# A change to a kernel

A Trainium2 kernel in raw Bass. Each change is traced through the code before it is run; then its result is given, and at the end why.

## The inputs

From the reference program:

~~~python
kernel_name = 'mk_decoder_preln_d2_seqx_r4_7cd703'
~~~

The reference program's inputs, by name, type and shape:

~~~text
x: float32 [16, 100, 256]
ctx_1024: float32 [16, 361, 256]
mask_BxSxS2_bk1: bool [16, 100, 361]
L0_attn_w_in: float32 [128, 256]
L0_attn_w_out: float32 [256, 128]
L0_attn_w_gate: float32 [256, 256]
L0_attn_b_gate: float32 [256]
L0_attn_log_decay: float32 [64]
L0_attn_frequency: float32 [64]
L0_attn_coupling: float32 [4, 16, 16]
L0_attn_w_mlp1: float32 [1024, 256]
L0_attn_b_mlp1: float32 [1024]
L0_attn_w_mlp2: float32 [256, 1024]
L0_attn_b_mlp2: float32 [256]
L0_attn_ln1_g: float32 [256]
L0_attn_ln1_b: float32 [256]
L0_attn_ln2_g: float32 [256]
L0_attn_ln2_b: float32 [256]
L0_xattn_Wq: float32 [256, 256]
L0_xattn_bq: float32 [256]
L0_xattn_Wk: float32 [256, 256]
L0_xattn_bk: float32 [256]
L0_xattn_Wv: float32 [256, 256]
L0_xattn_bv: float32 [256]
L0_xattn_Wo: float32 [256, 256]
L0_xattn_bo: float32 [256]
L0_ffn_group_centroids: float32 [8, 256]
L0_ffn_expert_centroids: float32 [32, 256]
L0_ffn_bias: float32 [32]
L0_ffn_wg: float32 [32, 256, 512]
L0_ffn_wu: float32 [32, 256, 512]
L0_ffn_wd: float32 [32, 512, 256]
L0_ffn_sg: float32 [256, 512]
L0_ffn_su: float32 [256, 512]
L0_ffn_sd: float32 [512, 256]
L1_attn_Wq: float32 [256, 256]
L1_attn_bq: float32 [256]
L1_attn_Wk: float32 [256, 256]
L1_attn_bk: float32 [256]
L1_attn_Wv: float32 [256, 256]
L1_attn_bv: float32 [256]
L1_attn_Wo: float32 [256, 256]
L1_attn_bo: float32 [256]
L1_xattn_Wq: float32 [256, 256]
L1_xattn_bq: float32 [256]
L1_xattn_Wk: float32 [256, 256]
L1_xattn_bk: float32 [256]
L1_xattn_Wv: float32 [256, 256]
L1_xattn_bv: float32 [256]
L1_xattn_Wo: float32 [256, 256]
L1_xattn_bo: float32 [256]
L1_ffn_gate_w: float32 [8, 256]
L1_ffn_gate_b: float32 [8]
L1_ffn_expert_bias: float32 [8]
L1_ffn_w1: float32 [8, 256, 1024]
L1_ffn_b1: float32 [8, 1024]
L1_ffn_w2: float32 [8, 1024, 256]
L1_ffn_b2: float32 [8, 256]
~~~

## The kernel

This version passes the check below. Parts that the changes do not touch are left out, as marked.

~~~python
from contextlib import contextmanager
import numpy as np
import concourse.bass as bass
from concourse import mybir
from concourse.alu_op_type import AluOpType as ALU
F32 = mybir.dt.float32
BF16 = mybir.dt.bfloat16
I32 = mybir.dt.int32
U32 = mybir.dt.uint32
U8 = mybir.dt.uint8
ACT = mybir.ActivationFunctionType
AX = mybir.AxisListType
P = 128
B, T, D = 16, 100, 256
G = 4
NG = B // G
GT = G * T
S2 = 361
H, DH = 16, 16
# ... lines 20 to 66 left out
BWIDTHS = [("ident_b", P), ("tile_diag", G * T), ("head_sel", H), ("before", T), ("ones_b", T)]
# ... lines 68 to 94 left out
def host_layout(inp):
# ... lines 96 to 99 left out
    def row(v):
        return np.broadcast_to(v[None, :], (P, v.shape[0]))
# ... lines 102 to 107 left out
    w_in_t = inp["L0_attn_w_in"].T
    bd = np.zeros((P, P), np.float32)
    for part in range(2):
        for h in range(4):
            at = part * NSTATE + 16 * h
            bd[at:at + 16, at:at + 16] = inp["L0_attn_coupling"][h]
    t = np.arange(T)
    keep = np.ones(T, np.float32)
    keep[[CHUNK - 1, T - 1]] = 0.0
    cos, sin = rope_tables()
    a = {
        "ident": np.eye(P, dtype=np.float32),
        "chunk_keep": np.tile(row(keep), (1, G)),
        "tidx": row(np.arange(CHUNK, dtype=np.float32)),
        "rot_sign": np.repeat(np.array([-1.0, 1.0], np.float32), NSTATE)[:, None],
        "freq": np.tile(inp["L0_attn_frequency"], 2)[:, None],
        "log_decay": np.tile(inp["L0_attn_log_decay"], 2)[:, None],
        "w_in": k_major(w_in_t), "w_in_swap": k_major(w_in_t[:, swap]),
        "w_gate": k_major(inp["L0_attn_w_gate"].T), "w_out": inp["L0_attn_w_out"].T,
        "coupling": bd, "coupling_swap": bd[:, swap],
        "ln1_g": col(inp["L0_attn_ln1_g"]), "ln1_b": col(inp["L0_attn_ln1_b"]),
        "ln2_g": col(inp["L0_attn_ln2_g"]), "ln2_b": col(inp["L0_attn_ln2_b"]),
        "b_gate_row": row(inp["L0_attn_b_gate"]),
        "w_mlp1": k_major(inp["L0_attn_w_mlp1"].T), "b_mlp1": col(inp["L0_attn_b_mlp1"]),
        "w_mlp2": k_major(inp["L0_attn_w_mlp2"].T), "b_mlp2_row": row(inp["L0_attn_b_mlp2"]),
        "rope_cos": cos, "rope_sin": sin,
        "centroids": rows_to(np.concatenate([inp["L0_ffn_expert_centroids"],
                                             inp["L0_ffn_group_centroids"]]), D),
        "f0_bias_row": row(inp["L0_ffn_bias"]),
        "f0_sg": k_major(inp["L0_ffn_sg"]), "f0_su": k_major(inp["L0_ffn_su"]),
        "f0_sd": k_major(inp["L0_ffn_sd"]), "iota_e": row(np.arange(E0, dtype=np.float32)),
        "f1_gate_w": k_major(inp["L1_ffn_gate_w"].T), "f1_gate_b_row": row(inp["L1_ffn_gate_b"]),
        "f1_ebias_row": row(inp["L1_ffn_expert_bias"]),
# ... lines 141 to 147 left out
    for x, name in (("x0", "L0_xattn"), ("x1", "L1_xattn")):
        for m in "qkvo":
            w, b = inp[f"{name}_W{m}"].T, inp[f"{name}_b{m}"]
# ... lines 151 to 155 left out
    for m in "qkvo":
        w, b = inp[f"L1_attn_W{m}"], inp[f"L1_attn_b{m}"]
# ... lines 158 to 167 left out
    bf = mybir.dt.np(BF16)
    big = np.zeros((P, G, T), np.float32)
    big[t, :, t] = 1.0
    head_sel = np.zeros((P, H), np.float32)
    for part in range(2):
        head_sel[SHIFT_ROW + part * H + np.arange(H), np.arange(H)] = 1.0
    before = np.zeros((P, T), np.float32)
    before[:T] = (t[:, None] < t[None, :])
    c = {"ident_b": np.eye(P), "tile_diag": big.reshape(P, -1), "head_sel": head_sel,
         "before": before, "ones_b": np.ones((P, T))}
    consts = np.concatenate([np.asarray(c[n], np.float32) for n, _ in BWIDTHS], axis=1).astype(bf)
    ctx = inp["ctx_1024"]
    return {
# ... lines 181 to 186 stand in the diff
        "wu": inp["L0_ffn_wu"].reshape(E0, KD, P, HID).transpose(0, 2, 1, 3),
        "wd": inp["L0_ffn_wd"].reshape(E0, HID // P, P, D).transpose(0, 2, 1, 3),
        "w1": inp["L1_ffn_w1"].reshape(E1, KD, P, FF).transpose(0, 2, 1, 3),
        "b1": inp["L1_ffn_b1"].reshape(E1, FF // P, P).transpose(0, 2, 1),
        "w2": inp["L1_ffn_w2"].reshape(E1, FF // P, P, D).transpose(0, 2, 1, 3),
        "b2": inp["L1_ffn_b2"],
    }
class Program:
    def __init__(self, nc, ins, out):
        self.nc = nc
        self.ins = ins
        self.out = out
        def dram(name, shape, dt=F32):
# ... lines 200 to 202 left out
        self.k_stack = [dram("k_stack_0", [B, 6, P, 2, S2], BF16), dram("k_stack_1", [2, 6, P, B, T], BF16),
                        dram("k_stack_2", [B, 6, P, 2, S2], BF16)]
# ... lines 205 to 245 left out
    def sbuf(name, shape, dt=F32):
        cm = nc.sbuf_tensor(f"{label}_{name}", shape, dt)
        cms.append(cm)
        return cm.__enter__()
# ... lines 250 to 258 left out
def stage_setup(prog):
    nc = prog.nc
    with stage(nc, "setup") as (sem, sbuf, psum):
# ... lines 262 to 275 left out
        with nc.Block() as block:
# ... lines 277 to 283 left out
            def _(v):
# ... lines 285 to 304 left out
                for table, by_pos in ((prog.rot_cos, halfa), (prog.rot_sin, sn)):
                    view = table[:].rearrange("p (g t) -> p g t", g=G)
                    for at in (0, CHUNK):
                        width = min(CHUNK, T - at)
                        step(nc.vector.tensor_copy(
                            view[:, :, at:at + width],
                            by_pos[:, 0:width].unsqueeze(1).broadcast_to([P, G, width])))
# ... lines 312 to 352 left out
def stage_mixer(prog):
# ... lines 354 to 359 left out
    with stage(nc, "mixer") as (sem, sbuf, psum):
        x_in = sem("x_in")
# ... lines 362 to 373 left out
        g_base = sem("g_base")
# ... lines 375 to 402 left out
        ctx = [sbuf(f"ctx{s}", [P, KD, S2]) for s in range(2)]
        full = [sbuf(f"full{l}", [P, KD, S2]) for l in range(2)]
        rest = [sbuf(f"rest{l}", [P, KD, S2]) for l in range(2)]
        part = [sbuf(f"part{s}", [P, 3, KD, S2], BF16) for s in range(4)]
# ... lines 407 to 410 left out
        def earlier(engine, semaphore, n, per=1):
            if not (isinstance(n, int) and n == 1):
                engine.wait_ge(semaphore, n * per - per)
        def wait_unit(engine, semaphore, n, u, back=0):
            if not (isinstance(n, int) and n * UNITS + (u + 1 - UNITS - back) <= 0):
                engine.wait_ge(semaphore, n * UNITS + (u + 1 - UNITS - back))
        def run(engine, front, step):
            front(1)
            step(1, 2)
            with engine.Fori(2, NG) as i:
                step(i, i + 1)
            step(NG, None)
        def group(dram, n):
            return dram[bass.ds((n - 1) * G, G)].rearrange("g t d -> t g d")
        with nc.Block() as block:
            @block.sync
            def _(sp):
                def front(n):
                    earlier(sp, x_free, n)
                    sp.dma_start(xg[:], group(x_dram, n)).then_inc(x_in, 16)
# ... lines 431 to 452 left out
            def _(ve):
# ... lines 454 to 462 left out
                def moments(k, src, n):
# ... lines 464 to 467 left out
                    ve.sem_inc(v_apart, 1)
# ... lines 469 to 479 left out
                def front(n, between=None):
                    earlier(ve, pe_x2t, n)
                    ve.wait_ge(x_in, n * 16)
# ... lines 483 to 491 left out
                def step(n, n_next):
# ... lines 493 to 552 left out
                    ve.wait_ge(g_base, n)
# ... lines 554 to 561 left out
            def _(g):
# ... lines 563 to 569 left out
                def next_ctx(n, n_next, j):
                    if n_next is not None or j + 2 < G:
                        wait_unit(g, pe_key, n, 2 * j + 1)
                        g.sem_inc(g_apart, 1)
# ... lines 574 to 580 left out
                def step(n, n_next):
# ... lines 582 to 588 left out
                    nc.gpsimd.tensor_tensor(base[:], base[:],
                                            prog.w("b_mlp2_row")[0:T].unsqueeze(1).broadcast_to([T, G, D]),
                                            ALU.add).then_inc(g_base, 1)
# ... lines 592 to 650 left out
            def _(pe):
# ... lines 652 to 716 left out
                run(pe, lambda n: None, step)
def stage_queries(prog, layer):
# ... lines 719 to 725 left out
    NK = len(KINDS)
    STORED = KD * len(Q_PARTS) * 16
    with stage(nc, f"queries{layer}") as (sem, sbuf, psum):
        x_in, v_stat, g_rstd, v_norm = sem("x_in"), sem("v_stat"), sem("g_rstd"), sem("v_norm")
# ... lines 730 to 754 left out
        def earlier(engine, semaphore, n, per=1):
            if not (isinstance(n, int) and n == 1):
                engine.wait_ge(semaphore, n * per - per)
        def run(engine, front, step):
            front(1)
            step(1, 2)
            with engine.Fori(2, NG) as i:
                step(i, i + 1)
            step(NG, None)
        def group(dram, n):
            return dram[bass.ds((n - 1) * G, G)].rearrange("g t d -> t g d")
        with nc.Block() as block:
            @block.sync
            def _(sp):
                def step(n, n_next):
                    if with_keys:
                        sp.wait_ge(a_xt, n)
                        sp.wait_ge(v_xt, n)
                        for k in range(KD):
                            sp.dma_start(prog.xn_t[bass.ds((n - 1) * G, G), :, k].rearrange("g p t -> p g t"),
                                         xt[:, k, :].rearrange("p (g t) -> p g t", g=G)).then_inc(xt_stored, 16)
                    for c, (_, stack, parts) in enumerate(KINDS):
                        sp.wait_ge(v_part3[c], n)
                        for m in range(KD):
                            for k, at, end, by in parts:
                                places = stack[m, at:end:by, :, bass.ds((n - 1) * G, G)].rearrange("g p b t -> p g (b t)")
                                sp.dma_start(places, part[c][:, k, m].unsqueeze(1).broadcast_to(places.shape)
                                             ).then_inc(stored[c], 16)
                with sp.Fori(1, NG + 1) as i:
                    sp.dma_start(xg[:, bass.ds((i - 1) * G, G), :], group(x_dram, i)).then_inc(x_in, 16)
                    sp.wait_ge(x_in, i * 16)
                    sp.sem_inc(landed, 1)
                run(sp, lambda n: None, step)
# ... lines 788 to 792 left out
            def _(ve):
                def x_of(n, j):
                    return xg[:, bass.ds(n * G + (j - G), 1), :].rearrange("t b d -> t (b d)")
                def moments(n):
                    ve.wait_ge(x_in, n * 16)
                    ve.sem_inc(v_apart, 1)
# ... lines 799 to 802 left out
                    ve.sem_inc(v_apart, 1)
# ... lines 804 to 819 left out
                def biased(n, c):
# ... lines 821 to 823 left out
                    for m in range(KD):
# ... lines 825 to 828 left out
                        for rot, (dst, table) in enumerate(((full[c], "rope_cos"), (turned[c], "rope_sin"))):
                            bias = prog.w(f"{name}_b{kind}" + ("_rot" if rot else ""))[:, m:m + 1]
                            ins = nc.vector.scalar_tensor_tensor(
                                dst[:, m, :].rearrange("p (g t) -> p g t", g=G),
                                banks_of(c, rot, m).rearrange("p (g t) -> p g t", g=G), bias,
                                prog.w(table).unsqueeze(1).broadcast_to([P, G, T]), ALU.add, ALU.mult)
# ... lines 835 to 869 left out
                run(ve, front, step)
# ... lines 871 to 878 left out
            def _(act):
# ... lines 880 to 894 left out
                run(act, turn, step)
            @block.tensor
            def _(pe):
# ... lines 898 to 920 left out
                run(pe, turn, step)
def stage_attention(prog, layer):
    nc = prog.nc
    name = ("x0", "s", "x1")[layer]
    masked = layer == 2
    NK = (S2, T, S2)[layer]
    x_dram, out_dram = prog.x[(1, 3, 4)[layer]], prog.x[(2, 4, 5)[layer]]
    v_src = prog.xn_t if layer == 1 else prog.ins["ctx_t"]
    NKT = -(-NK // P)
    KEYS = [(k * P, min(P, NK - k * P)) for k in range(NKT)]
    WIDE_Q, WIDE_K = (T, NK) if layer == 1 else (P, P)
    Q_SPAN = -(-((H // 2 - 1) * T + WIDE_Q) // 32) * 32
    K_SPAN = -(-((H // 2 - 1) * NK + NKT * WIDE_K) // 32) * 32
    M_SPAN = NKT * P
    HB = min(512 // NK, 4)
    NU = H // (2 * HB)
    NQ = H // G
    NPU = NQ * NKT
    HH = H // 2
    at_unit = {-(-(u + 1) * (NPU - (NKT > 1)) // NU) - 1: u for u in range(NU)}
    if NKT > 1:
        LAST_AV, SHIFT_B, ROWS, TURN, OUT, SHIFT_A = 1, 2, 3, 5, 7, 9
        av_at = {3 * g + 4: g for g in range(NQ - 1)}
    else:
        LAST_AV, SHIFT_B, ROWS, TURN, OUT, SHIFT_A = 0, 0, 1, 2, 3, 3
        av_at = {g + 1: g for g in range(NQ - 1)}
    with stage(nc, f"attn{layer}") as (sem, sbuf, psum):
# ... lines 948 to 955 stand in the diff
        a_shift = [pair(f"a_shift{h}_") for h in range(2)]
        pe_val, v_val = pair("pe_val"), pair("v_val")
        pe_prob, a_prob = pair("pe_prob"), pair("a_prob")
        pe_av = pair("pe_av")
        a_acc = pair("a_acc")
        pe_rows, v_rows, pe_turn, v_turn, pe_out, v_out = (
            pair(n) for n in ("pe_rows", "v_rows", "pe_turn", "v_turn", "pe_out", "v_out"))
        v_link = [pair(f"v_link{k}_") for k in range(6)]
        stored, out_free = pair("stored"), pair("out_free")
        consts_set = sem("consts_set")
        heads_set = sem("heads_set")
        g_order = sem("g_order")
        v_apart = sem("v_apart")
        q_sb = [sbuf(f"q{s}", [P, 2, Q_SPAN], BF16) for s in range(2)]
        k_sb = [sbuf(f"k{s}", [P, 2, K_SPAN], BF16) for s in range(2)]
        src = [sbuf(f"src{s}", [P, KD, NK]) for s in range(2)]
        xin = [sbuf(f"xin{s}", [T, D]) for s in range(2)]
        base = [sbuf(f"base{s}", [T, D]) for s in range(2)]
        xo = [sbuf(f"xo{s}", [T, D]) for s in range(2)]
        val = [sbuf(f"val{s}", [P, NKT, H, 2 * DH]) for s in range(2)]
        prob = sbuf("prob", [P, 2, NKT, GT])
        nmax = [sbuf(f"nmax{s}", [T, H]) for s in range(2)]
        split = [[sbuf(f"split{h}_{s}", [T, 2, H], BF16) for s in range(2)] for h in range(2)]
        acc = sbuf("acc", [P, GT])
        rden = sbuf("rden", [T, H])
        rows = sbuf("rows", [T, H, DH])
        turned = sbuf("turned", [P, KD, T])
# ... lines 983 to 988 stand in the diff
        ps_acc = psum("ps_acc", [P, 512])
        ps_misc = psum("ps_misc", [P, 512])
        ident, ident_b = prog.w("ident"), prog.c("ident_b")
        def by_head(tile, h, n):
            return tile[:, h, 0:HH * n].rearrange("p (h n) -> p h n", h=HH)
        def seq(s, n):
            return n * 2 + (s - 2)
        def run(engine, head, step, tail):
            head(0, 1, None)
            step(0, 1, None, 1)
            with engine.Fori(1, 7) as i:
                step(1, i, i, i + 1)
                step(0, i + 1, i, i + 1)
            step(1, 7, 7, 8)
            step(0, 8, 7, 8)
            step(1, 8, 8, None)
            tail(1, 8)
        with nc.Block() as block:
            @block.sync
            def _(sp):
                def load_half(s, n, h):
                    b = seq(s, n)
                    for dst, n_cols, stack, of_context in ((q_sb[s], T, prog.q_stack[layer], False),
                                                           (k_sb[s], NK, prog.k_stack[layer], layer != 1)):
                        rows_of = (stack[bass.ds(b, 1), :, :, h].rearrange("b g (d h) n -> (b g d) h n", h=HH)
                                   if of_context else
                                   stack[h, :, :, bass.ds(b, 1)].rearrange("g (d h) b t -> (g d) h (b t)", h=HH))
                        sp.dma_start(by_head(dst, h, n_cols)[0:SHIFT_ROW], rows_of).then_inc(half_in[h][s], 16)
                def load_src(s, n):
                    sp.dma_start(src[s][:], v_src[bass.ds(seq(s, n), 1)].rearrange("b p k n -> p (b k) n")
                                 ).then_inc(src_in[s], 16)
                def load_x(s, n):
                    sp.dma_start(xin[s][:], x_dram[bass.ds(seq(s, n), 1)].rearrange("b t d -> t (b d)")
                                 ).then_inc(x_in[s], 16)
# ... lines 1023 to 1028 stand in the diff
                                 ).then_inc(stored[s], 16)
                    sp.wait_ge(stored[s], n * 16)
                    sp.sem_inc(out_free[s], 1)
                def step(s, n, n_prev, n_next, more=True):
                    if more:
# ... lines 1034 to 1039 stand in the diff
                        load_x(s, n + 1)
                        sp.wait_ge(pe_prob[s], n * NPU - NPU // 2)
                        load_half(s, n + 1, 0)
                    if n_prev is not None:
                        store(1 - s, n_prev)
                    if more:
                        sp.wait_ge(pe_prob[s], n * NPU)
                        load_half(s, n + 1, 1)
                for s in range(2):
                    sp.sem_inc(out_free[s], 1)
# ... lines 1050 to 1055 stand in the diff
                step(0, 1, None, 1)
                with sp.Fori(1, 7) as i:
                    step(1, i, i, i + 1)
                    step(0, i + 1, i, i + 1)
                step(1, 7, 7, 8)
                step(0, 8, 7, 8, more=False)
                step(1, 8, 8, None, more=False)
                store(1, 8)
            @block.tensor
            def _(pe):
                def score_unit(s, n, u, n_cur):
                    if u == 0 or u == NU // 2:
                        pe.wait_ge(half_in[2 * u // NU][s], n * 32)
                    if u >= 2:
                        pe.wait_ge(v_max[s], n * NU - NU + u - 1)
                    elif n_cur is not None:
                        pe.wait_ge(v_val[1 - s], n_cur)
                    for j in range(2):
                        for hh in range(HB):
                            h = (u * 2 + j) * HB + hh
                            out = ps_score[0:WIDE_Q, (u % 2) * 2 + j, hh * NK:(hh + 1) * NK]
                            at_q, at_k = h % HH * T, h % HH * NK
                            ins = nc.tensor.matmul(out, q_sb[s][0:SHIFT_ROW, h // HH, at_q:at_q + WIDE_Q],
                                                   k_sb[s][0:SHIFT_ROW, h // HH, at_k:at_k + NK],
                                                   start=True, stop=True)
                    ins.then_inc(pe_score[s], 1)
                def values(s, n):
                    pe.wait_ge(src_in[s], n * 16)
                    for t, (at, rows_) in enumerate(KEYS):
                        if t % 2 == 0:
                            pe.wait_ge(v_max[s], n * NU - (1 if len(KEYS) > 2 and t < 2 else 0))
# ... lines 1087 to 1093 left out
                                        split[h][s][:].rearrange("t a h -> t (a h)"), ident_b[0:T, 0:T]
                                        ).then_inc(pe_shift[h][s], 1)
                def prob_unit(s, n, k, n_prev):
                    q4, t = k // NKT, k % NKT
                    at = KEYS[t][0]
                    if k == 0 and masked:
                        pe.wait_ge(g_mask[s], n)
                    if k % (NPU // 2) == 0:
                        if isinstance(n, int):
                            pe.wait_ge(heads_set, 4)
                        pe.wait_ge(a_shift[2 * k // NPU][s], n)
                    if k >= 2:
                        pe.wait_ge(a_prob[s], n * NPU - NPU + k - 1)
# ... lines 1107 to 1113 stand in the diff
                        h = q4 * G + j
# ... lines 1115 to 1122 stand in the diff
                        pe.wait_ge(v_val[s], n)
# ... lines 1124 to 1130 stand in the diff
                                                   prob[0:rows_, q4 % 2, t, j * T:(j + 1) * T],
                                                   start=(t == 0), stop=(t == NKT - 1))
                    ins.then_inc(pe_av[s], 1)
                def to_rows(s, n):
                    pe.wait_ge(a_acc[s], n)
                    for q4 in range(NQ):
                        ins = nc.tensor.transpose(ps_misc[0:T, q4 * P:(q4 + 1) * P], acc[:, q4 * T:(q4 + 1) * T], ident)
                    ins.then_inc(pe_rows[s], 1)
                def turn(s, n):
                    pe.wait_ge(v_rows[s], n)
                    for k in range(KD):
                        ins = nc.tensor.transpose(ps_misc[:, k * T:(k + 1) * T],
                                                  rows[:].rearrange("t h d -> t (h d)")[:, k * P:(k + 1) * P],
# ... lines 1144 to 1151 left out
                def head(s, n, n_cur):
# ... lines 1153 to 1156 left out
                def step(s, n, n_prev, n_next):
                    for k in range(NPU):
                        prob_unit(s, n, k, n_prev)
                        if k == LAST_AV and n_prev is not None:
                            weigh_values(1 - s, n_prev, NQ - 1, None)
                        if k in av_at:
                            weigh_values(s, n, av_at[k], n_prev)
                        if k == SHIFT_B:
                            pe.wait_ge(a_shift[0][s], n)
                            shift_rows(s, n, 1)
                        if n_prev is not None:
                            if k == ROWS:
                                pe.wait_ge(a_shift[1][s], n)
                                to_rows(1 - s, n_prev)
                            if k == TURN:
                                turn(1 - s, n_prev)
                            if k == OUT:
                                project(1 - s, n_prev)
                        if n_next is not None:
                            if k in at_unit:
                                score_unit(1 - s, n_next, at_unit[k], n)
                            if k == SHIFT_A:
                                if n_prev is not None:
                                    pe.wait_ge(v_out[1 - s], n_prev)
# ... lines 1181 to 1185 left out
                def tail(s, n):
                    weigh_values(s, n, NQ - 1, None)
                    pe.wait_ge(v_out[1 - s], n)
                    to_rows(s, n)
                    turn(s, n)
                    project(s, n)
                pe.wait_ge(consts_set, 1)
                run(pe, head, step, tail)
            @block.scalar
            def _(act):
                def shift_rows(s, n, h):
                    act.wait_ge(pe_shift[h][s], n)
                    nc.scalar.copy(by_head(q_sb[s], h, T)[SHIFT_ROW:P],
                                   ps_misc[:].bitcast(BF16)[SHIFT_ROW:P, 0:T].unsqueeze(1).broadcast_to([32, HH, T])
                                   ).then_inc(a_shift[h][s], 1)
                def head(s, n, _):
                    shift_rows(s, n, 0)
                def step(s, n, n_prev, n_next):
                    for k in range(NPU):
                        q4, t = k // NKT, k % NKT
                        rows_ = KEYS[t][1]
                        act.wait_ge(pe_prob[s], n * NPU - NPU + k + 1)
                        if t == 0:
                            if q4 >= 2:
                                act.wait_ge(pe_av[s], n * NQ - NQ + q4 - 1)
                            elif n_prev is not None:
                                act.wait_ge(pe_av[1 - s], n_prev * NQ + q4 - 1)
                        nc.scalar.activation(prob[0:rows_, q4 % 2, t, :], ps_prob[k % 2][0:rows_, 0:GT], ACT.Exp,
                                             scale=DH ** -0.5).then_inc(a_prob[s], 1)
                        if k == LAST_AV and n_prev is not None:
                            tail(1 - s, n_prev)
                        if k == SHIFT_B:
                            shift_rows(s, n, 1)
                        if k == SHIFT_A and n_next is not None:
                            shift_rows(1 - s, n_next, 0)
                def tail(s, n):
                    act.wait_ge(pe_av[s], n * NQ)
                    nc.scalar.copy(acc[:], ps_acc[:, 0:GT]).then_inc(a_acc[s], 1)
                for s in range(2):
                    for h in range(2):
                        nc.scalar.copy(by_head(k_sb[s], h, NK)[SHIFT_ROW:P],
                                       prog.c("head_sel")[SHIFT_ROW:P, h * HH:(h + 1) * HH].unsqueeze(2)
                                       .broadcast_to([32, HH, NK])).then_inc(heads_set, 1)
                run(act, head, step, tail)
            @block.vector
            def _(ve):
                def score_unit(s, n, u):
                    ve.wait_ge(pe_score[s], n * NU - NU + u + 1)
                    if masked:
                        if u == 0:
                            ve.wait_ge(g_mask[s], n)
                        ve.sem_inc(v_apart, 1)
                        for j in range(2):
                            h = u * 2 + j
                            ins = nc.vector.tensor_tensor_reduce(
                                masked_score[:, h % HH, :], ps_score[0:T, (u % 2) * 2 + j, 0:NK], mask[s][:, 0:NK], -1.0, -FLOOR,
# ... lines 1242 to 1251 left out
                def split_shift(s, n, h):
                    here = nmax[s][:, h * HH:(h + 1) * HH]
                    ve.wait_ge(v_max[s], n * NU - NU + (h + 1) * NU // 2)
                    nc.vector.tensor_copy(split[h][s][:, 0, h * HH:(h + 1) * HH], here).then_inc(v_link[2 + h][s], 1)
                    ve.wait_ge(v_link[2 + h][s], n)
                    nc.vector.tensor_tensor(split[h][s][:, 1, h * HH:(h + 1) * HH], here,
                                            split[h][s][:, 0, h * HH:(h + 1) * HH], ALU.subtract
                                            ).then_inc(v_split[h][s], 1)
                def values(s, n):
                    for t, (_, rows_) in enumerate(KEYS):
                        ve.wait_ge(pe_val[s], n * NKT - (NKT - 1 - t))
# ... lines 1263 to 1266 left out
                def to_rows(s, n):
# ... lines 1268 to 1271 left out
                    nc.vector.tensor_tensor(rows[:], heads[:, :, 0:DH], rden[:].unsqueeze(2).broadcast_to([T, H, DH]),
# ... lines 1273 to 1277 left out
                def project(s, n):
                    ve.wait_ge(g_base[s], n)
# ... lines 1280 to 1282 left out
                def head(s, n, _):
# ... lines 1284 to 1286 left out
                def step(s, n, n_prev, n_next):
                    for k in range(NPU):
                        if n_prev is not None:
                            if k == ROWS:
                                to_rows(1 - s, n_prev)
                            if k == TURN:
                                turn(1 - s, n_prev)
                            if k == OUT:
                                project(1 - s, n_prev)
# ... lines 1296 to 1300 left out
                def tail(s, n):
                    to_rows(s, n)
                    turn(s, n)
                    project(s, n)
                for s in range(2):
                    nc.vector.memset(val[s][:, :, :, DH:DH + 1], 1.0)
                    nc.vector.memset(val[s][:, :, :, DH + 1:], 0.0)
                    if layer != 1:
                        nc.vector.memset(q_sb[s][0:SHIFT_ROW, :, HH * T:], 0.0)
                        nc.vector.memset(k_sb[s][:, :, HH * NK:], 0.0)
                    if masked:
# ... lines 1312 to 1316 left out
                run(ve, head, step, tail)
            @block.gpsimd
            def _(g):
                def set_base(s, n, before):
                    if before is not None:
                        g.wait_ge(*before)
                    if not (isinstance(n, int) and n == 1):
                        g.wait_ge(v_out[s], n - 1)
                    g.wait_ge(x_in[s], n * 16)
                    nc.gpsimd.tensor_tensor(base[s][:], xin[s][:], prog.w(f"{name}_bo_row")[0:T], ALU.add
                                            ).then_inc(g_base[s], 1)
                def set_mask(s, n, n_prev, before):
                    if before is not None:
                        g.wait_ge(*before)
                    if n_prev is not None:
                        g.wait_ge(pe_prob[s], n_prev * NPU)
# ... lines 1333 to 1348 stand in the diff
    NKT = len(KEYS)
    HH = H // 2
    NU = HH
    NQ = H // G
    NPU = NQ * NKT
    NC_ = E0 + NGRP
    Q_WIDE = -(-((HH - 1) * T + P) // 32) * 32
    K_WIDE = -(-((HH - 1) * S2 + NKT * P) // 32) * 32
    SCORE_AT = {1: 0, 2: 1, 4: 2, 5: 3, 6: 4, 8: 5, 9: 6, 10: 7}
    AV_AT = {4: 0, 7: 1, 10: 2}
    LAST_AV, SHIFT_B, ROWS, TURN, OUT, SHIFT_A = 1, 2, 3, 5, 7, 9
    STATS, NORMAL, LOGITS, SOFTEN = 8, 11, 1, 8
    ROUTE_AT = (0, 2, 4, 6, 8, 10, 12, 14, 16, 20, 23, 25, 27, 29, 31, 33)
    HOT_PART, POS_PART = 8, 10
    def route_part(b, k):
        for m in range(NG - 1):
            at = (b - (G * m + G + 1)) * NPU + k - LOGITS - 1
# ... lines 1366 to 1370 left out
    with stage(nc, "cross0") as (sem, sbuf, psum):
        def pair(label):
            return [sem(f"{label}{s}") for s in range(2)]
        half_in = [pair(f"half_in{h}_") for h in range(2)]
        src_in, x_in = pair("src_in"), pair("x_in")
        g_base, pe_score, v_max = sem("g_base"), sem("pe_score"), sem("v_max")
        v_coarse, v_split, pe_shift, a_shift = (pair(n) for n in ("v_coarse", "v_split", "pe_shift", "a_shift"))
        pe_val, a_val, pe_prob, a_prob, pe_av, a_acc = (
            sem(n) for n in ("pe_val", "a_val", "pe_prob", "a_prob", "pe_av", "a_acc"))
# ... lines 1380 to 1387 left out
        rows_stored = pair("rows_stored")
# ... lines 1389 to 1395 left out
        w_in = [pair(f"w_in{k}_") for k in range(3)]
        rows_in, pe_turned, v_turned = pair("rows_in"), pair("pe_turned"), pair("v_turned")
        pe_pre = [pair(f"pe_pre{m}_") for m in range(NUP)]
        a_act = [pair(f"a_act{m}_") for m in range(NUP)]
        v_gated = [pair(f"v_gated{m}_") for m in range(NUP)]
        pe_sum, a_out, added = pair("pe_sum"), pair("a_out"), sem("added")
        q_sb = [sbuf(f"q{s}", [P, 2, Q_WIDE], BF16) for s in range(2)]
        k_sb = [sbuf(f"k{s}", [P, 2, K_WIDE], BF16) for s in range(2)]
        src = [sbuf(f"src{s}", [P, KD, S2]) for s in range(2)]
        xin = [sbuf(f"xin{s}", [T, D]) for s in range(2)]
        base = [sbuf(f"base{s}", [T, D]) for s in range(2)]
        val = [sbuf(f"val{s}", [P, NKT, H, 2 * DH]) for s in range(2)]
        prob = sbuf("prob", [P, 2, NKT, GT])
# ... lines 1409 to 1443 left out
        keep = sbuf("keep", [T, G, TOPK])
# ... lines 1445 to 1461 left out
        query_flat = [q_sb[s][:].rearrange("p h n -> p (h n)") for s in range(2)]
        val_flat = [val[s][:].rearrange("p k h d -> p (k h d)") for s in range(2)]
        prob_flat = prob[:].rearrange("p a k n -> p (a k n)")
# ... lines 1465 to 1478 left out
        def by_head(tile, h, n):
            return tile[:, h, 0:HH * n].rearrange("p (h n) -> p h n", h=HH)
        def earlier(engine, semaphore, n, per=1):
# ... lines 1482 to 1485 left out
        with nc.Block() as block:
            @block.sync
            def _(sp):
                def load_half(b, h):
                    s = b % 2
                    sp.dma_start(by_head(q_sb[s], h, T)[0:SHIFT_ROW],
                                 prog.q_stack[0][h, :, :, b:b + 1].rearrange("g (d h) b t -> (g d) h (b t)", h=HH)
                                 ).then_inc(half_in[h][s], 16)
                    sp.dma_start(by_head(k_sb[s], h, S2)[0:SHIFT_ROW],
                                 prog.k_stack[0][b:b + 1, :, :, h].rearrange("b g (d h) n -> (b g d) h n", h=HH)
                                 ).then_inc(half_in[h][s], 16)
                def load_src(b):
                    sp.dma_start(src[b % 2][:], prog.ins["ctx_t"][b]).then_inc(src_in[b % 2], 16)
                def load_x(b):
                    sp.dma_start(xin[b % 2][:], prog.x[1][b]).then_inc(x_in[b % 2], 16)
# ... lines 1501 to 1517 left out
                for b in range(B):
                    if b + 2 < B:
                        sp.wait_ge(pe_val, NKT * (b + 1))
                        load_src(b + 2)
                        sp.wait_ge(g_base, b + 1)
                        load_x(b + 2)
                        sp.wait_ge(pe_prob, NPU * b + NPU // 2)
# ... lines 1525 to 1527 left out
                    if b + 2 < B:
                        sp.wait_ge(pe_prob, NPU * (b + 1))
# ... lines 1530 to 1535 left out
                sp.wait_ge(pe_prob, NPU * (B - 1))
                load_up(0)
                sp.wait_ge(pe_av, NQ * (B - 1))
                load_down(0)
                store_rows(B - 1)
                sp.wait_ge(pe_av, NQ * B)
# ... lines 1542 to 1558 left out
            def _(pe):
                def score_unit(b, u):
# ... lines 1561 to 1565 left out
                    elif b > 0:
                        pe.wait_ge(a_val, NKT * b)
                    for j in range(2):
                        h = 2 * u + j
                        at_q, at_k = h % HH * T, h % HH * S2
                        ins = nc.tensor.matmul(ps_score[:, (u % 2) * 2 + j, 0:S2],
# ... lines 1572 to 1574 left out
                def values(b):
                    s = b % 2
                    pe.wait_ge(src_in[s], 16 * (b // 2 + 1))
# ... lines 1578 to 1591 left out
                def prob_unit(b, k):
                    s, q4, t = b % 2, k // NKT, k % NKT
                    at, done = KEYS[t][0], b * NPU + k
                    if k % (NPU // 2) == 0:
                        pe.wait_ge(a_shift[2 * k // NPU], b + 1)
                    if done >= 2:
                        pe.wait_ge(a_prob, done - 1)
                    for j in range(G):
                        h = q4 * G + j
                        at_q, at_k = h % HH * T, h % HH * S2 + at
# ... lines 1602 to 1605 left out
                def weigh_values(b, q4):
                    if q4 == 0:
                        pe.wait_ge(a_val, NKT * (b + 1))
                        if b > 0:
                            pe.wait_ge(a_acc, b)
                    for t, (_, rows_) in enumerate(KEYS):
                        pe.wait_ge(a_prob, b * NPU + q4 * NKT + t + 1)
# ... lines 1613 to 1653 left out
                        nc.tensor.matmul(out, prog.c("before")[0:T, :], any_hot[:, j, :], start=True, stop=False)
# ... lines 1655 to 1808 left out
            def _(act):
                def exp(b, k):
                    q4, t = k // NKT, k % NKT
                    rows_ = KEYS[t][1]
                    act.wait_ge(pe_prob, b * NPU + k + 1)
                    if t == 0 and b * NQ + q4 >= 2:
                        act.wait_ge(pe_av, b * NQ + q4 - 1)
                    nc.scalar.activation(prob[0:rows_, q4 % 2, t, :], ps_prob[k % 2][0:rows_, 0:GT], ACT.Exp,
                                         scale=DH ** -0.5).then_inc(a_prob, 1)
                def keep_acc(b):
                    act.wait_ge(pe_av, NQ * (b + 1))
                    nc.scalar.copy(acc[:], ps_acc[:, 0:GT]).then_inc(a_acc, 1)
                def values(b):
                    for t, (_, rows_) in enumerate(KEYS):
                        act.wait_ge(pe_val, NKT * b + t + 1)
# ... lines 1824 to 1847 left out
                for s in range(2):
                    for h in range(2):
                        nc.scalar.copy(by_head(k_sb[s], h, S2)[SHIFT_ROW:P],
                                       prog.c("head_sel")[SHIFT_ROW:P, h * HH:(h + 1) * HH].unsqueeze(2)
                                       .broadcast_to([32, HH, S2])).then_inc(heads_set, 1)
# ... lines 1853 to 1907 left out
            def _(ve):
# ... lines 1909 to 1921 left out
                def split_shift(b, h):
                    here, into = nmax[b % 2][:, h * HH:(h + 1) * HH], split[h][b % 2]
                    ve.wait_ge(v_max, b * NU + (h + 1) * NU // 2)
                    nc.vector.tensor_copy(into[:, 0, h * HH:(h + 1) * HH], here).then_inc(v_coarse[h], 1)
# ... lines 1926 to 1935 left out
                def project(b):
                    ve.wait_ge(g_base, b + 1)
# ... lines 1938 to 1964 left out
                def route(m, part, bank):
# ... lines 1966 to 2006 left out
                    elif part == 6:
# ... lines 2008 to 2013 left out
                        nc.vector.tensor_tensor(gap[:], etop[:, :, 0:TOPK],
                                                etop[:, :, 0:1].broadcast_to([T, G, TOPK]), ALU.subtract).then_inc(v_gap, 1)
# ... lines 2016 to 2032 left out
                    elif part == POS_PART:
                        ve.wait_ge(pe_pos, m + 1)
                        nc.vector.tensor_tensor(
                            prod[:], hot[:],
                            bank[0:T, POS_COLS:POS_COLS + G * E0].rearrange("p (g e) -> p g e", g=G).unsqueeze(2)
                            .broadcast_to([T, G, TOPK, E0]), ALU.mult).then_inc(v_pos, 1)
# ... lines 2039 to 2078 left out
                def shared_out(m):
                    ve.wait_ge(pe_down, m + 1)
                    for h in range(2):
                        here = prog.x2[:, m * G + 2 * h:m * G + 2 * h + 2, :]
# ... lines 2083 to 2187 left out
            def _(g):
                def set_base(b):
                    if b >= 2:
                        g.wait_ge(v_out, b - 1)
                    g.wait_ge(x_in[b % 2], 16 * (b // 2 + 1))
                    nc.gpsimd.tensor_tensor(base[b % 2][:], xin[b % 2][:], bias_sum[:], ALU.add).then_inc(g_base, 1)
                    g.wait_ge(g_base, b + 1)
# ... lines 2195 to 2264 left out
def stage_route1(prog):
    nc = prog.nc
    x_dram = prog.x[5]
    with stage(nc, "route1") as (sem, sbuf, psum):
        x_in, v_stat, g_rstd, v_norm = sem("x_in"), sem("v_stat"), sem("g_rstd"), sem("v_norm")
# ... lines 2270 to 2302 left out
        def earlier(engine, semaphore, n, per=1):
            if not (isinstance(n, int) and n == 1):
                engine.wait_ge(semaphore, n * per - per)
        def run(engine, front, step):
            front(1)
            step(1, 2)
            with engine.Fori(2, NG) as i:
                step(i, i + 1)
            step(NG, None)
        with nc.Block() as block:
            @block.sync
            def _(sp):
                with sp.Fori(1, NG + 1) as i:
                    sp.dma_start(xg[:, bass.ds((i - 1) * G, G), :],
                                 x_dram[bass.ds((i - 1) * G, G)].rearrange("g t d -> t g d")).then_inc(x_in, 16)
                    sp.wait_ge(x_in, i * 16)
                    sp.sem_inc(landed, 1)
# ... lines 2320 to 2339 left out
            def _(act):
                def front(n):
                    act.wait_ge(v_norm, n)
                    nc.scalar.copy(kept[:, bass.ds((n - 1) * G, G), :], xf[:]).then_inc(a_keep, 1)
# ... lines 2344 to 2371 left out
            def _(ve):
# ... lines 2373 to 2375 left out
                def moments(n):
                    ve.wait_ge(x_in, n * 16)
                    ve.sem_inc(v_apart, 1)
# ... lines 2379 to 2382 left out
                    ve.sem_inc(v_apart, 1)
# ... lines 2384 to 2398 left out
                def step(n, n_next):
                    used = [0]
                    def link(ins, apart=False):
# ... lines 2402 to 2404 left out
                        if apart:
                            ve.sem_inc(v_apart, 1)
# ... lines 2407 to 2419 left out
                    if n_next is not None:
# ... lines 2421 to 2424 left out
                        ve.sem_inc(v_apart, 1)
# ... lines 2426 to 2431 left out
                    nc.vector.tensor_tensor(
                        hot[:, bass.ds((n - 1) * G, G), :],
                        prog.w("iota_e")[0:T, 0:E1].unsqueeze(1).broadcast_to([T, G, E1]),
                        argf[:, :, 0:1].broadcast_to([T, G, E1]), ALU.is_equal).then_inc(v_hot, 1)
# ... lines 2436 to 2469 left out
def stage_experts1(prog):
# ... lines 2471 to 2474 left out
    with stage(nc, "experts1") as (sem, sbuf, psum):
        def pair(label):
            return [sem(f"{label}{s}") for s in range(2)]
# ... lines 2478 to 2493 left out
        def earlier(engine, semaphore, n, per=1):
            if not (isinstance(n, int) and n == 1):
                engine.wait_ge(semaphore, n * per - per)
        def run(engine, body):
            body(1, False)
            with engine.Fori(2, ROUNDS) as i:
                body(i, False)
            body(ROUNDS, True)
        with nc.Block() as block:
# ... lines 2503 to 2522 left out
            def _(g):
                def body(n, last):
                    for s in range(2):
                        earlier(g, pe_xt[s], n)
                        g.dma_start(xe[s][:], prog.expert_in.rearrange("(c p) d -> c p d", p=P)
                                    [bass.ds(n * 2 + (s - 2), 1)].rearrange("c p d -> p (c d)")).then_inc(rows_in[s], 16)
# ... lines 2529 to 2606 left out
def stage_combine1(prog):
    nc = prog.nc
    with stage(nc, "combine1") as (sem, sbuf, psum):
        x_in, got_in = ([sem(f"{n}{k}") for k in range(NG)] for n in ("x_in", "got_in"))
# ... lines 2611 to 2613 left out
        with nc.Block() as block:
            @block.sync
            def _(sp):
                for k in range(NG):
                    here = slice(k * G, (k + 1) * G)
                    sp.dma_start(acc[:, here], prog.x[5][here].rearrange("g t d -> t g d")).then_inc(x_in[k], 16)
                for k in range(NG):
                    here = slice(k * G, (k + 1) * G)
                    sp.wait_ge(v_out, k + 1)
                    sp.dma_start(prog.out[here].rearrange("g t d -> t g d"), acc[:, here]).then_inc(stored, 16)
                sp.wait_ge(stored, NG * 16)
            @block.gpsimd
            def _(g):
                for b in range(B):
                    g.indirect_dma_start(got[:, b, :], None, prog.expert_out,
                                         bass.IndirectOffsetOnAxis(prog.row1[:, b:b + 1], 0)).then_inc(got_in[b // G], 16)
            @block.vector
            def _(ve):
                for k in range(NG):
                    here = slice(k * G, (k + 1) * G)
                    ve.wait_ge(x_in[k], 16)
                    ve.wait_ge(got_in[k], 16 * G)
                    nc.vector.tensor_tensor(acc[:, here], got[:, here], acc[:, here], ALU.add).then_inc(v_out, 1)
def build(nc, ins, out):
    prog = Program(nc, ins, out)
# ... lines 2639 to 2655 left out
    ins = {name[3:]: nc.dram_tensor(name, a.shape, mybir.dt.from_np(a.dtype), kind="ExternalInput").ap()
           for name, a in arrays.items()}
# ... lines 2658 to 2661 left out
~~~

## The check

Each version is built for the chip and then run in the instruction-level simulator with its race detector on. The run must end, and the outputs must be finite and agree with the reference within bounds. A version can fail by a data race, a semaphore race, a deadlock, NaN or inf, wrong values, a read of memory that it has not written, or a refusal by the build. The simulator fills memory that was never written with NaN and refuses most reads of bytes that still belong to an earlier tile.

## Change 1, to the kernel above

~~~diff
--- before.py
+++ after.py
@@ -181,6 +181,7 @@
         "x": inp["x"],
         "ctx_t": ctx.reshape(B, S2, KD, P).transpose(0, 3, 2, 1),
         "mask": inp["mask_BxSxS2_bk1"],
+        "mask_t": inp["mask_BxSxS2_bk1"][:, :, S2 // P * P:].transpose(0, 2, 1),
         "packed": packed,
         "consts": consts,
         "wg": inp["L0_ffn_wg"].reshape(E0, KD, P, HID).transpose(0, 2, 1, 3),
@@ -948,8 +949,8 @@
         def pair(label):
             return [sem(f"{label}{s}") for s in range(2)]
         half_in = [pair(f"half_in{h}_") for h in range(2)]
-        src_in, x_in, mask_in = pair("src_in"), pair("x_in"), pair("mask_in")
-        g_base, g_mask = pair("g_base"), pair("g_mask")
+        src_in, x_in, mask_in, keep_in = pair("src_in"), pair("x_in"), pair("mask_in"), pair("keep_in")
+        g_base, g_mask, g_keep, g_kept = pair("g_base"), pair("g_mask"), pair("g_keep"), pair("g_kept")
         pe_score, v_max = pair("pe_score"), pair("v_max")
         v_split = [pair(f"v_split{h}_") for h in range(2)]
         pe_shift = [pair(f"pe_shift{h}_") for h in range(2)]
@@ -983,6 +984,10 @@
         if masked:
             mask8 = [sbuf(f"mask8_{s}", [T, NK], U8) for s in range(2)]
             mask = [sbuf(f"mask{s}", [T, M_SPAN], BF16) for s in range(2)]
+            LAST = NKT - 1
+            TAIL = KEYS[LAST][1]
+            mask8_t = [sbuf(f"mask8_t{s}", [TAIL, T], U8) for s in range(2)]
+            keep = [sbuf(f"keep{s}", [TAIL, T]) for s in range(2)]
             masked_score = sbuf("masked_score", [T, HH, NK], BF16)
         ps_score = psum("ps_score", [P, 4, 512])
         ps_prob = [psum(f"ps_prob{k}", [P, 512]) for k in range(2)]
@@ -1023,6 +1028,9 @@
                 def load_mask(s, n):
                     sp.dma_start(mask8[s][:], prog.ins["mask"][bass.ds(seq(s, n), 1)].rearrange("b t n -> t (b n)")
                                  ).then_inc(mask_in[s], 16)
+                def load_keep(s, n):
+                    sp.dma_start(mask8_t[s][:], prog.ins["mask_t"][bass.ds(seq(s, n), 1)].rearrange("b n t -> n (b t)")
+                                 ).then_inc(keep_in[s], 16)
                 def store(s, n):
                     sp.wait_ge(v_out[s], n)
                     sp.dma_start(out_dram[bass.ds(seq(s, n), 1)].rearrange("b t d -> t (b d)"), xo[s][:]
@@ -1034,6 +1042,8 @@
                         if masked:
                             sp.wait_ge(g_mask[s], n)
                             load_mask(s, n + 1)
+                            sp.wait_ge(g_keep[s], n)
+                            load_keep(s, n + 1)
                         sp.wait_ge(pe_val[s], n * NKT)
                         load_src(s, n + 1)
                         sp.wait_ge(g_base[s], n)
@@ -1050,6 +1060,7 @@
                     load_half(s, 1, 0)
                     if masked:
                         load_mask(s, 1)
+                        load_keep(s, 1)
                     load_half(s, 1, 1)
                     load_src(s, 1)
                     load_x(s, 1)
@@ -1107,7 +1118,8 @@
                     elif n_prev is not None:
                         pe.wait_ge(a_prob[1 - s], n_prev * NPU + k - 1)
                     out = ps_prob[k % 2]
-                    if masked:
+                    by_matmul = masked and t < LAST
+                    if by_matmul:
                         nc.tensor.matmul(out[:, 0:GT], mask[s][:, at:at + P], prog.c("tile_diag")[0:T, :],
                                          start=True, stop=False)
                     for j in range(G):
@@ -1115,8 +1127,8 @@
                         at_q, at_k = h % HH * T, h % HH * NK + at
                         ins = nc.tensor.matmul(out[0:WIDE_K, j * T:(j + 1) * T],
                                                k_sb[s][:, h // HH, at_k:at_k + WIDE_K],
-                                               q_sb[s][:, h // HH, at_q:at_q + T], start=not masked,
-                                               stop=not masked or j == G - 1)
+                                               q_sb[s][:, h // HH, at_q:at_q + T], start=not by_matmul,
+                                               stop=not by_matmul or j == G - 1)
                     ins.then_inc(pe_prob[s], 1)
                 def weigh_values(s, n, q4, n_prev):
                     if q4 == 0:
@@ -1124,7 +1136,10 @@
                         if n_prev is not None:
                             pe.wait_ge(a_acc[1 - s], n_prev)
                     for t, (_, rows_) in enumerate(KEYS):
-                        pe.wait_ge(a_prob[s], n * NPU + (q4 * NKT + t + 1 - NPU))
+                        if masked and t == LAST:
+                            pe.wait_ge(g_kept[s], n * NQ + (q4 + 1 - NQ))
+                        else:
+                            pe.wait_ge(a_prob[s], n * NPU + (q4 * NKT + t + 1 - NPU))
                         for j in range(G):
                             ins = nc.tensor.matmul(ps_acc[32 * j:32 * j + 32, q4 * T:(q4 + 1) * T],
                                                    val[s][0:rows_, t, q4 * G + j, :],
@@ -1333,16 +1348,46 @@
                     g.wait_ge(mask_in[s], n * 16)
                     g.sem_inc(g_order, 1)
                     nc.gpsimd.tensor_scalar(mask[s][:, 0:NK], mask8[s][:], BIG, None, ALU.mult).then_inc(g_mask[s], 1)
+                def set_keep(s, n, before):
+                    g.wait_ge(*before)
+                    g.wait_ge(keep_in[s], n * 16)
+                    nc.gpsimd.tensor_scalar(keep[s][:], mask8_t[s][:], -1.0, 1.0, ALU.mult, ALU.add).then_inc(g_keep[s], 1)
+                def keep_probs(s, n, q4, before):
+                    g.wait_ge(*before)
+                    g.wait_ge(a_prob[s], n * NPU + (q4 * NKT + NKT - NPU))
+                    here = prob[0:TAIL, q4 % 2, LAST, :].rearrange("p (h t) -> p h t", h=G)
+                    nc.gpsimd.scalar_tensor_tensor(here, here, 2.0, keep[s][:].unsqueeze(1).broadcast_to([TAIL, G, T]),
+                                                   ALU.min, ALU.mult).then_inc(g_kept[s], 1)
                 def head(s, n, _):
                     if masked:
                         set_mask(s, n, None, None)
-                    set_base(s, n, (g_mask[s], n) if masked else None)
+                        set_keep(s, n, (g_mask[s], n))
+                    set_base(s, n, (g_keep[s], n) if masked else None)
                 def step(s, n, n_prev, n_next):
                     if n_next is not None:
                         if masked:
-                            set_mask(1 - s, n_next, n_prev, (g_base[s], n))
-                        set_base(1 - s, n_next, (g_mask[1 - s], n_next) if masked else (g_base[s], n))
-                run(g, head, step, lambda *a: None)
+                            set_mask(1 - s, n_next, n_prev, (g_kept[1 - s], n_prev * NQ - 1) if n_prev is not None
+                                     else (g_base[s], n))
+                            if n_prev is not None:
+                                keep_probs(1 - s, n_prev, NQ - 1, (g_mask[1 - s], n_next))
+                            set_keep(1 - s, n_next, (g_kept[1 - s], n_prev * NQ) if n_prev is not None
+                                     else (g_mask[1 - s], n_next))
+                        set_base(1 - s, n_next, (g_keep[1 - s], n_next) if masked else (g_base[s], n))
+                    elif masked:
+                        keep_probs(1 - s, n_prev, NQ - 1, (g_base[s], n))
+                    if masked:
+                        for q4 in range(NQ - 1):
+                            if q4 > 0:
+                                before = (g_kept[s], n * NQ + (q4 - NQ))
+                            elif n_next is not None:
+                                before = (g_base[1 - s], n_next)
+                            else:
+                                before = (g_kept[1 - s], n_prev * NQ)
+                            keep_probs(s, n, q4, before)
+                def tail(s, n):
+                    if masked:
+                        keep_probs(s, n, NQ - 1, (g_kept[s], n * NQ - 1))
+                run(g, head, step, tail)
 def stage_cross_experts(prog):
     nc = prog.nc
     KEYS = [(at, min(P, S2 - at)) for at in range(0, S2, P)]
~~~

### Trace

1. The diff, hunk by hunk.
 - Host: new input `mask_t`, keys 256..360 of the mask, shape [16, 105, 100].
 - Semaphores: pairs `keep_in`, `g_keep`, `g_kept`.
 - SBUF: `mask8_t` [105, 100] U8 and `keep` [105, 100] F32, two each; `LAST` = 2, `TAIL` = 105.
 - Sync: `load_keep`, issued before the loop and in `step` after `g_keep[s]` reaches n.
 - Tensor `prob_unit`: no mask matmul for t = 2; start and stop become True per head there (banks `ps_prob[k % 2]`).
 - Tensor `weigh_values`: for t = 2 the wait is on `g_kept[s]` instead of `a_prob[s]`.
 - Gpsimd: `set_keep`, in-place `keep_probs` on `prob[0:105, q4 % 2, 2, :]`, a new order in `head` and `step`, and a new `tail`.

2. Shapes and space. `S2 // P * P` = 256, and 361 - 256 = 105 = `KEYS[2][1]`, so the DMA destination [105, 100] matches "b n t -> n (b t)" with b = 1. Growth per partition is 2*100 + 2*400 = 1000 bytes before padding, which is small. Six semaphores are added. The ones listed in this stage come to about 80, against the 256 per NeuronCore.

3. Operands of the Pool instructions. `here` is a view of `prob`, SBUF F32 with 105 partitions from 0; `keep` is SBUF with the same partitions, broadcast over G. Neither is PSUM, which GpSimd cannot access. `here` as [105, 4, 100] matches the broadcast `[TAIL, G, T]`. `mask8_t` is written in full by DMA before `set_keep` reads it, since `keep_in[s]` must reach n*16.

4. PSUM groups at t = 2. Does start=True for each head damage a neighbour? Each matmul is a complete group on its own columns j*100..j*100+99 and nothing accumulates afterwards. The cleared bits leave the data of the other heads in place, as the Trainium skill's PSUM page states. This closes.

5. Values at t = 2. Without the mask term, a masked key may give a large exponential. The min with 2.0 bounds it, and the multiply by `keep` = 1 - mask gives 0. For a kept key the exponential is near or below 1, because the shift is the maximum. This assumes that mask 1 means removed; the value of `BIG` is left out, so the sign is not settled here.

6. Reuse of `prob`. ACT writes q4 = 2 only after `pe_av[s]` reaches n*4 - 3, meaning the weighing of q4 = 0 is done, and that weighing itself waited for `g_kept`. Across batches, q4 = 0 and 1 wait on `pe_av[1 - s]` at n_prev*4 - 1 and n_prev*4. The overwrite is ordered behind the in-place Pool access. This closes.

7. Reuse of `keep` and `mask8_t`. `set_keep(1 - s, n_next, ...)` waits for `g_kept[1 - s]` at n_prev*4, the last reader of the old `keep`. `load_keep` waits for `g_keep[s]` at n. Both close.

8. Constants for the progress check. NKT = 3, NQ = 4, NPU = 12. `LAST_AV, SHIFT_B, ROWS, TURN, OUT, SHIFT_A = 1, 2, 3, 5, 7, 9`, and `av_at` = {4: 0, 7: 1, 10: 2}. `weigh_values(s, n, 0, ...)` is therefore issued at k = 4, `turn` of the previous batch at k = 5 and `project` of the previous batch at k = 7.

9. First trip, `step(0, 1, None, 1)`. Gpsimd runs `set_mask(1, 1, None, (g_base[0], 1))`, `set_keep(1, 1)` and `set_base(1, 1)`. The last skips the `v_out` wait because n is the int 1. Then come `keep_probs(0, 1, 0..2)`, which wait for `a_prob[0]` at 3, 6 and 9. PE at k = 4 needs `g_kept[0]` >= 1*4 + (0+1-4) = 1, and the first `keep_probs` gives it after ACT has done three units. `g_kept[0]` reaches 3. This step runs through.

10. Second trip, `step(1, i, i, i + 1)` with i = 1: s = 1, n = 1, n_prev = 1, n_next = 2. Gpsimd in program order:
 - `set_mask(0, 2, 1, (g_kept[0], 3))`: `g_kept[0]` is 3, `pe_prob[0]` reaches 12, and the mask for n = 2 was requested by Sync after `g_mask[0]` reached 1. Passes.
 - `keep_probs(0, 1, 3, (g_mask[0], 2))`: `a_prob[0]` reaches 12. `g_kept[0]` becomes 4.
 - `set_keep(0, 2, (g_kept[0], 4))`: passes, since `load_keep(0, 2)` was requested after `g_keep[0]` >= 1.
 - `set_base(0, 2, (g_keep[0], 2))`: n = i + 1 is not an int, so `g.wait_ge(v_out[s], n - 1)` waits for `v_out[0]` >= 1.
 - Only after that comes `keep_probs(1, 1, 0, (g_base[0], 2))`.

11. Who raises `v_out[0]` to 1? Vector does, in `project(0, 1)`, reached in its `step` through `if k == OUT: project(1 - s, n_prev)`, for the output of batch (0, 1). The increment line itself is left out. But `store` sends `xo[s]` after `v_out[s]` reaches n, and PE waits for `v_out[1 - s]` at k = 9, just after its own projection at k = 7. That output is made from the projection matmuls in `project(0, 1)` on PE, issued at k = 7 of this same step. They in turn rest on `turn` at k = 5.

12. Can PE get to k = 5 of this step? At k = 1, `weigh_values(0, 1, 3, None)` needs `g_kept[0]` >= 4, which step 10 supplies. `to_rows(0, 1)` at k = 3 can run. At k = 4 comes `weigh_values(1, 1, 0, 1)`. For t = 0 and 1 it waits on `a_prob[1]` and passes. For t = 2 it executes `pe.wait_ge(g_kept[s], n * NQ + (q4 + 1 - NQ))`, that is `g_kept[1]` >= 1. The sole source of that increment is `keep_probs(1, 1, 0)`, behind the blocked `set_base(0, 2)`.

13. The cycle: PE at k = 4 waits for `g_kept[1]` >= 1. Gpsimd waits for `v_out[0]` >= 1 before `keep_probs(1, 1, 0)`. Vector waits for the projection of (0, 1), whose matmuls PE issues at k = 7, after k = 4. Could Sync or ACT break it? Neither increments `v_out` or `g_kept`. Could Vector produce `v_out` without PE? Only by projecting data that PE has not made. In the passing version Pool waited at the same `v_out`, but the k = 4 weighing waited on `a_prob` for t = 2 too, not on `g_kept`, so PE was free to go on. The swap of the wait adds the missing edge.

14. Remaining places, briefly. In `step(1, 8, 8, None)` no `set_base` stands in front, and `tail` waits for `g_kept[1]` at 31 and `a_prob[1]` at 96, which are consistent counts. Those trips are never reached.

15. Weighing. The hang is met in batch (1, 1) of layer 2, on every schedule, since it rests on program order and semaphore counts alone. The sign of the mask matters only for values. No race found above comes first. The forecast is a deadlock between PE at `g_kept[1]` and Pool at `v_out[0]`.

Verdict before the run: it deadlocks (chance of passing: 3 in 100).

### Result

The version was refused by the build.

~~~text
ValueError: I-14721: Engine Pool is invalid for TensorScalarPtr instruction. Must be DVE. A scalar_tensor_tensor runs only on the Vector engine (DVE), and the compiler refuses the program. Use nc.vector.scalar_tensor_tensor
  line 1390, in _: run(g, head, step, tail)
  line 1003, in run: step(0, 1, None, 1)
  line 1386, in step: keep_probs(s, n, q4, before)
  line 1359, in keep_probs: nc.gpsimd.scalar_tensor_tensor(here, here, 2.0, keep[s][:].unsqueeze(1).broadcast_to([TAIL, G, T]),
~~~

## Why change 1 failed

Another version passed the same check. Against the failing version (the hunks that bear on the fault; 2 others are left out):

~~~diff
--- before.py
+++ after.py
@@ -950,7 +953,8 @@
             return [sem(f"{label}{s}") for s in range(2)]
         half_in = [pair(f"half_in{h}_") for h in range(2)]
         src_in, x_in, mask_in, keep_in = pair("src_in"), pair("x_in"), pair("mask_in"), pair("keep_in")
-        g_base, g_mask, g_keep, g_kept = pair("g_base"), pair("g_mask"), pair("g_keep"), pair("g_kept")
+        g_base, g_mask, g_keep, g_capped, g_kept = (
+            pair(n) for n in ("g_base", "g_mask", "g_keep", "g_capped", "g_kept"))
         pe_score, v_max = pair("pe_score"), pair("v_max")
         v_split = [pair(f"v_split{h}_") for h in range(2)]
         pe_shift = [pair(f"pe_shift{h}_") for h in range(2)]
@@ -1351,13 +1355,17 @@
                 def set_keep(s, n, before):
                     g.wait_ge(*before)
                     g.wait_ge(keep_in[s], n * 16)
+                    g.sem_inc(g_order, 1)
                     nc.gpsimd.tensor_scalar(keep[s][:], mask8_t[s][:], -1.0, 1.0, ALU.mult, ALU.add).then_inc(g_keep[s], 1)
                 def keep_probs(s, n, q4, before):
                     g.wait_ge(*before)
                     g.wait_ge(a_prob[s], n * NPU + (q4 * NKT + NKT - NPU))
                     here = prob[0:TAIL, q4 % 2, LAST, :].rearrange("p (h t) -> p h t", h=G)
-                    nc.gpsimd.scalar_tensor_tensor(here, here, 2.0, keep[s][:].unsqueeze(1).broadcast_to([TAIL, G, T]),
-                                                   ALU.min, ALU.mult).then_inc(g_kept[s], 1)
+                    g.sem_inc(g_order, 1)
+                    nc.gpsimd.tensor_scalar(here, here, 2.0, None, ALU.min).then_inc(g_capped[s], 1)
+                    g.wait_ge(g_capped[s], n * NQ + (q4 + 1 - NQ))
+                    nc.gpsimd.tensor_tensor(here, here, keep[s][:].unsqueeze(1).broadcast_to([TAIL, G, T]),
+                                            ALU.mult).then_inc(g_kept[s], 1)
                 def head(s, n, _):
                     if masked:
                         set_mask(s, n, None, None)
@@ -1366,13 +1374,13 @@
                 def step(s, n, n_prev, n_next):
                     if n_next is not None:
                         if masked:
-                            set_mask(1 - s, n_next, n_prev, (g_kept[1 - s], n_prev * NQ - 1) if n_prev is not None
-                                     else (g_base[s], n))
+                            set_mask(1 - s, n_next, n_prev, (g_base[s], n))
                             if n_prev is not None:
                                 keep_probs(1 - s, n_prev, NQ - 1, (g_mask[1 - s], n_next))
                             set_keep(1 - s, n_next, (g_kept[1 - s], n_prev * NQ) if n_prev is not None
                                      else (g_mask[1 - s], n_next))
-                        set_base(1 - s, n_next, (g_keep[1 - s], n_next) if masked else (g_base[s], n))
+                        else:
+                            set_base(1 - s, n_next, (g_base[s], n))
                     elif masked:
                         keep_probs(1 - s, n_prev, NQ - 1, (g_base[s], n))
                     if masked:
@@ -1380,10 +1388,12 @@
                             if q4 > 0:
                                 before = (g_kept[s], n * NQ + (q4 - NQ))
                             elif n_next is not None:
-                                before = (g_base[1 - s], n_next)
+                                before = (g_keep[1 - s], n_next)
                             else:
                                 before = (g_kept[1 - s], n_prev * NQ)
                             keep_probs(s, n, q4, before)
+                        if n_next is not None:
+                            set_base(1 - s, n_next, (g_kept[s], n * NQ - 1))
                 def tail(s, n):
                     if masked:
                         keep_probs(s, n, NQ - 1, (g_kept[s], n * NQ - 1))
~~~

The rule comes from the message: `scalar_tensor_tensor` runs only on the Vector engine, and the Pool form is refused.

The cause is in `keep_probs`: `nc.gpsimd.scalar_tensor_tensor(here, here, 2.0, ..., ALU.min, ALU.mult)`. The printed `head` never calls `keep_probs`. The first call therefore comes from `run`, at `step(0, 1, None, 1)`, in the loop `for q4 in range(NQ - 1)` with q4 = 0. That is the call chain the message prints. The error is raised while the instruction is being created, so no wait, count or schedule plays a part.

The repair replaces the fused instruction with two others, `nc.gpsimd.tensor_scalar(here, here, 2.0, None, ALU.min)` and `nc.gpsimd.tensor_tensor(here, here, keep[s]..., ALU.mult)`. The passing kernel already issues both kinds on Pool, in `set_mask` and `set_base`. Because the second reads what the first wrote, the repair adds `g_capped`. The wait `g.wait_ge(g_capped[s], n * NQ + (q4 + 1 - NQ))` is for exactly the increment of that minimum.

This is a cure: the min with 2.0 and the product with `keep` are computed as before, and the refused instruction is gone.

On a chip. The build refuses this version, so no program exists and nothing reaches a chip.

The trace in hindsight. Step 3 went wrong. It tested "Operands of the Pool instructions" for memory, partitions and shape, and assumed that Pool has the instruction itself. The printed code gave a warning: the other printed `scalar_tensor_tensor` is `nc.vector.scalar_tensor_tensor` in the queries stage, while Pool's printed arithmetic before the change is `tensor_tensor` and `tensor_scalar`. Knowing the checker's engine rule would have settled it. Step 9 is false for the same reason: it says that `step(0, 1, None, 1)` "runs through", but the `keep_probs` call in that very step is where the build stopped.

Steps 10 to 13 follow a second fault that was not run, since the build stopped earlier. By the printed order it is likely real: PE at k = 4 waits for `g_kept[1]` >= 1, Pool sits in `set_base(0, 2)` at `v_out[0]` >= 1, and PE's projection of that batch comes at k = 7. The passing version does not have it. There `set_base(1 - s, n_next, (g_kept[s], n * NQ - 1))` follows the three `keep_probs` calls.

Step 15 ranked the hang first, although a refusal while building precedes any wait.

To carry over. When a change puts a new kind of instruction on an engine, check first that this engine has that instruction, before its operands, shapes or waits. `scalar_tensor_tensor` on Pool is refused, and when it is split into two instructions the second needs a wait on the first or an explicit drain between them.
